# A change to a kernel

A Trainium2 kernel in raw Bass. Each change is traced through the code before it is run; then its result is given, and at the end why.

## The kernel

This version passes the check below. Parts that the changes do not touch are left out, as marked.

~~~python
from contextlib import ExitStack
import concourse.bass as bass
from concourse import mybir
F32 = mybir.dt.float32
I32 = mybir.dt.int32
BF16 = mybir.dt.bfloat16
F16 = mybir.dt.float16
ALU = mybir.AluOpType
ACT = mybir.ActivationFunctionType
X_AXIS = mybir.AxisListType.X
BIG = 1.0e30
TINY = 1.0e-30
# ... lines 13 to 15 left out
class Count:
    def __init__(self, n=0):
        self.n = n
        self.reg = None
        self.per = 0
    def up(self, k=1):
        self.n += k
        return self.at()
    def at(self, ahead=0):
        if self.reg is None:
            return self.n + ahead
        return self.reg * self.per + (self.n + ahead)
    def enter(self, reg, per):
        self.reg, self.per, self.first = reg, per, self.n
    def leave(self, turns):
        assert self.n - self.first == self.per, (self.n - self.first, self.per)
        self.n = self.first + self.per * turns
        self.reg = None
def gnn_kernel(nc, x, src, dst, edge_attr, W_gat, attn_l, attn_r, W_ih, W_hh, b_ih, b_hh,
               lambda_max, cheb_W, cheb_b, src_W, src_b, dst_W, dst_b, attn, weight, beta, out):
    N, D = x.shape
    E = src.shape[0]
    H = attn_l.shape[0]
    P = 128
    NP = 125
    J = N // NP
    T = E // NP
    L = 25
    CH = T // L
    TURNS = (CH - 3) // 2
    HG = D + 1
    C0 = H * HG + H
    C1 = HG + 1
# ... lines 49 to 53 left out
    YROW = CELLS * CELLS * CORNERS * D
# ... lines 55 to 59 left out
    GROUPS = [range(g, min(g + GT, J)) for g in range(0, J, GT)]
    MID = N // 2
    assert MID <= 2048
    BANK = 512
# ... lines 64 to 69 stand in the diff
            return ctx.enter_context(nc.sbuf_tensor(name, shape, dt))
        def sem(name):
            return ctx.enter_context(nc.semaphore(name))
        def dram(name, shape, dt=F32):
            return nc.dram_tensor(name, shape, dt, kind="Internal").ap()
        tab0_dram = dram("tab0_dram", (N, W0))
        tab_cheb_dram = [dram("tab_cheb0_dram", (N, D)), dram("tab_cheb1_dram", (N, D))]
        tab_fsrc_dram = dram("tab_fsrc_dram", (N, D))
# ... lines 78 to 83 stand in the diff
        starts32_dram = dram("starts32_dram", (P * T, D))
        scan0_dram = dram("scan0_dram", (P * T, C0))
# ... lines 86 to 88 left out
        fence = sb("fence", [P, 2])
        same = sb("same", [NP, T])
        ident = sb("ident", [P, P])
        ones = sb("ones", [P, P])
# ... lines 93 to 100 left out
        node_f = sb("node_f", [NP, J])
# ... lines 102 to 111 left out
        rows = sb("rows", [P, 2, L * W0])
        scan = sb("scan", [P, 2, L * C0])
        edges_d = sb("edges_d", [P, T * D])
# ... lines 115 to 125 left out
        small = sb("small", [NP, 4, H])
        X = sb("X", [NP, J, D])
# ... lines 128 to 134 stand in the diff
        work2 = sb("work2", [NP, J, D])
# ... lines 136 to 146 stand in the diff
        w_lr = sb("w_lr", [D, 2 * H])
# ... lines 148 to 152 left out
        w_x = sb("w_x", [D + 1, P])
# ... lines 154 to 159 left out
        ps = ctx.enter_context(nc.psum_tensor("ps", [P, 8, 512], F32))
        consts_made = sem("consts_made")
# ... lines 162 to 164 left out
        weights_loaded = sem("weights_loaded")
        starts_cleared = sem("starts_cleared")
        vec_done = sem("vec_done")
# ... lines 168 to 173 left out
        vec_for_sync = sem("vec_for_sync")
# ... lines 175 to 183 left out
        local_in = sem("local_in")
# ... lines 185 to 190 stand in the diff
        chunk_scanned = sem("chunk_scanned")
        rows_turned = sem("rows_turned")
        scan_stored = [sem("scan_stored0"), sem("scan_stored1")]
        slot_in = [sem(f"slot_in{c}") for c in range(SLOTS)]
        slot_idx_in = [sem(f"slot_idx_in{c}") for c in range(SLOTS)]
# ... lines 196 to 203 left out
        src_grid = src.rearrange("(p t) -> p t", t=T)
# ... lines 205 to 208 left out
        def chunks(eng, counts, step, between=None):
            before = [c.n for c, per in counts]
            step(0, 0, 0)
            step(1, 1, L)
            if between:
                between()
            counts = [(c, c.n - n if per is None else per) for (c, per), n in zip(counts, before)]
            with eng.Fori(0, TURNS) as turn:
                for c, per in counts:
                    c.enter(turn, per)
                step(2, 0, turn * (2 * L) + 2 * L)
                step(3, 1, turn * (2 * L) + 3 * L)
            for c, per in counts:
                c.leave(TURNS)
            step(CH - 1, 0, (CH - 1) * L)
        PASSES = {
            "gat": (tab0_dram, W0, scan0_dram, C0, H),
            "cheb0": (tab_cheb_dram[0], D, scanD_dram, D, 0),
            "cheb1": (tab_cheb_dram[1], D, scanD_dram, D, 0),
            "gatv2": (tab_fsrc_dram, D, scan1_dram, C1, 1),
# ... lines 229 to 234 stand in the diff
            z = [free[:, b * C * L:(b + 1) * C * L].rearrange("p (c t) -> p c t", t=L) for b in range(2)]
# ... lines 236 to 238 left out
        at = 2 * LS * YROW
# ... lines 240 to 253 left out
        with nc.Block() as block:
            @block.sync
            def _(sp):
# ... lines 257 to 263 stand in the diff
                    (att_lr[:, 0, :], attn_l.rearrange("h f -> (h f)").partition_broadcast(D)),
                    (att_lr[:, 1, :], attn_r.rearrange("h f -> (h f)").partition_broadcast(D)),
# ... lines 266 to 289 left out
                for a in range(0, T * D, 2 * L * C0):
                    sp.dma_start(flat[:, a:a + 2 * L * C0], whole).then_inc(starts_cleared, SLOT)
                def store_table(a, t):
                    sp.wait_ge(vec_for_sync, vec_sync.up())
                    sp.dma_start(nodes(a), t).then_inc(table_stored, SLOT)
                def load_edges(a, width, lots):
# ... lines 296 to 301 stand in the diff
                    def step(k, b, t0):
# ... lines 303 to 322 stand in the diff
                store_table(tab_cheb_dram[1], tabf[0:NP, 0:J * D])
                run_pass("cheb1")
# ... lines 325 to 360 left out
            def _(pool):
# ... lines 362 to 364 left out
                fences = Count()
# ... lines 366 to 369 left out
                pool.memset(first_i[:, :], 0).then_inc(consts_made, 1)
                pool.memset(end_i[:, :], 0).then_inc(consts_made, 1)
                pool.memset(start_i[:, :], int(SKIP)).then_inc(consts_made, 1)
                pool.memset(mend_get_i[:, :], 0).then_inc(consts_made, 1)
                pool.memset(mend_put_i[:, :], int(SKIP)).then_inc(consts_made, 1)
# ... lines 375 to 383 stand in the diff
                    (before_pq, ALU.is_gt, 0, 1, -1),
                    (shift, ALU.is_equal, 1, 1, -1),
                ]:
                    pool.affine_select(t[:, :], ones[:, :], [[st, P]], op, 0.0, base=base,
                                       channel_multiplier=cm).then_inc(consts_made, 1)
# ... lines 389 to 397 left out
                def run_pass(name):
                    table, width, scan_dram, C, heads = PASSES[name]
                    n = ORDER.index(name)
                    def step(k, b, t0):
                        pool.wait_ge(idx_in[b], loaded[b].up(SLOT))
                        if k >= 2:
                            pool.wait_ge(rows_used, used.up())
                        if fences.n:
                            pool.wait_ge(fence_done, fences.at())
# ... lines 407 to 413 stand in the diff
                    for b in range(2):
                        pool.wait_ge(scan_stored[b], stored[b].up(SLOT * ((CH + 1 - b) // 2)))
# ... lines 416 to 434 left out
                pool.wait_ge(vec_for_sync, 5)
                scatter_starts(starts32_dram, D)
# ... lines 437 to 442 stand in the diff
                slots_used = Count()
# ... lines 444 to 450 left out
                with pool.Fori(0, CH - 1) as turn:
                    for c in idx_n:
                        c.enter(turn, SLOT)
                    slots_used.enter(turn, SLOTS)
                    for c in range(SLOTS):
                        pool.wait_ge(slot_idx_in[c], idx_n[c].up(SLOT))
                        pool.wait_ge(slot_used, slots_used.up())
                        gather_slot(c)
                for c in idx_n:
                    c.leave(CH - 1)
                slots_used.leave(CH - 1)
                pool.wait_ge(vec_for_sync, 7)
                scatter_starts(starts32_dram, D)
                pool.wait_ge(table_stored, tables.up(2 * SLOT))
                gather(first_row[:, 0:D], tab_xn_dram, first_i[:, 0:1], first_in)
                run_pass("agnn")
            @block.tensor
            def _(pe):
                operand, group, copied = Count(), Count(), Count()
                def in_groups(product, groups=GROUPS):
                    for tiles in groups:
                        n = group.n
                        if n >= 2:
                            pe.wait_ge(group_copied, n - 1)
                        for a, j in enumerate(tiles):
                            ins = product(ps[:, n % 2, :], a, j)
                        ins.then_inc(group_in_psum, 1)
                        group.up()
                def all_copied():
# ... lines 480 to 487 stand in the diff
# ... lines 488 to 490 left out
                    for h in range(heads):
                        ins = pe.matmul(ps[0:NP, 6, h * NP:(h + 1) * NP], ones[0:NP, 0:NP], diag[:, h, :],
# ... lines 493 to 495 left out
                    for h in range(heads):
                        ins = pe.transpose(ps[0:NP, 7, h * NP:(h + 1) * NP], cross[:, h * NP:(h + 1) * NP],
# ... lines 498 to 505 left out
                def sum_into_sources():
                    hot, act_hot, part = Count(), Count(), Count()
                    def turn_of(begin, end):
                        for c in range(SLOTS):
                            pe.wait_ge(parts_ready, part.up())
                            for t in range(LS):
# ... lines 512 to 515 left out
                                for at in range(0, N, BANK):
                                    n = min(BANK, N - at)
                                    ins = pe.matmul(ps[0:3 * D, at // BANK, 0:n], parts[:, c, t, :],
# ... lines 519 to 522 left out
                    with pe.Fori(0, CH - 2) as turn:
                        part.enter(turn, SLOTS)
                        act_hot.enter(turn, len(ACT_HOT))
                        hot.enter(turn, L - len(ACT_HOT))
                        turn_of(False, False)
# ... lines 528 to 538 stand in the diff
                pe.wait_ge(vec_for_pe, operand.up())
# ... lines 540 to 556 left out
                in_groups(lambda bank, a, j: pe.transpose(bank[:, a * NP:(a + 1) * NP], aggn[:, j, :],
                                                          ident[0:NP, 0:NP]))
# ... lines 559 to 565 stand in the diff
                mend("cheb1")
# ... lines 567 to 570 left out
                in_groups(lambda bank, a, j: pe.matmul(bank[0:D, a * NP:(a + 1) * NP], w_cheb[:, :],
# ... lines 572 to 578 stand in the diff
                in_groups(lambda bank, a, j: pe.transpose(bank[0:D, a * NP:(a + 1) * NP], X[:, j, :],
# ... lines 580 to 591 left out
            def _(act):
                group, arg, value = Count(), Count(), Count()
                def copy_groups(place, source, func=ACT.Copy, groups=GROUPS):
                    for tiles in groups:
                        bank = ps[:, group.n % 2, :]
# ... lines 597 to 603 left out
                def columns(tiles):
# ... lines 605 to 610 stand in the diff
                        act.wait_ge(scan_stored[b], stored[b].at())
# ... lines 612 to 615 left out
                def softmax_pass(name):
# ... lines 617 to 623 stand in the diff
                            keep.rearrange("p (h g) t -> p h g t", g=HG)[:, :, :, 1:L],
                            rw[:, b, 0, 0:heads, 1:L].unsqueeze(2).broadcast_to([NP, heads, HG, L - 1]),
                            ACT.Copy).then_inc(keep_ready, 1)
                        to, of, maxima = turn_rows(k, b, C, z[b])
# ... lines 628 to 640 stand in the diff
                        nc.scalar.activation(keep[:, :, 1:L],
                                             samec[:, b, 1:L].unsqueeze(1).broadcast_to([NP, D, L - 1]),
                                             ACT.Copy).then_inc(act_for_vec, 1)
# ... lines 644 to 651 stand in the diff
                apply(ACT.Sqrt, nodew[:, 4, :])
# ... lines 653 to 671 left out
                for j in range(J):
# ... lines 673 to 678 left out
                    for v in range(CELLS):
                        for a in range(2):
                            ins = nc.scalar.activation(
                                to[:, v, :, a, :].rearrange("p u (b c) -> p u b c", b=2),
                                made_[:, a:a + CELLS, v:v + 2, :], ACT.Copy)
                    ins.then_inc(group_copied, 1)
# ... lines 685 to 690 stand in the diff
                            if (c, t) not in ACT_HOT:
                                continue
                            if half.n:
                                act.wait_ge(act_onehot_ready, half.at())
# ... lines 695 to 715 left out
            def _(vec):
# ... lines 717 to 726 left out
                def settle():
                    vec.wait_ge(vec_done, own.up())
# ... lines 729 to 734 left out
                vec.memset(smallT[D:D + 1, :], 1.0)
# ... lines 736 to 742 stand in the diff
                vec.tensor_copy(base_f[:, :], base_i[0:NP, :])
                vec.tensor_copy(ends[:, 1:2], dst_i[:, T - 1:T]).then_inc(vec_done, 1)
                settle()
                for i in range(2):
                    ins = vec.tensor_scalar(diag[:, i, :], ident[0:NP, 0:NP], ends[:, i:i + 1], None, ALU.mult)
# ... lines 748 to 754 stand in the diff
                vec.tensor_copy(w_ihT[:, :], ps[:, 2, 0:3 * D])
                for h in range(H):
                    ins = vec.tensor_copy(w_gatBD[h * D:(h + 1) * D, h * D:(h + 1) * D],
                                          ps[h * D:(h + 1) * D, 2, 3 * D:4 * D])
                ins.then_inc(vec_for_pe, 1)
# ... lines 760 to 789 left out
                settle()
# ... lines 791 to 796 stand in the diff
                vec.tensor_copy(tab[0:NP, :, 0:D], X[:, :, :])
                vec.tensor_copy(scat[0:NP, :, 0:H], lr[:, :, H:2 * H])
                vec.tensor_copy(tab[0:NP, :, D:W0], lr).then_inc(vec_for_sync, 1)
                flat = work[:, :, :].rearrange("p j c -> p (j c)")[:, 0:T]
                vec.tensor_scalar(flat, dst_i[:, :], ends[:, 0:1], None, ALU.is_equal).then_inc(vec_done, 1)
# ... lines 802 to 840 left out
                def fill_edges(width, at, filled=vec_done):
# ... lines 842 to 844 left out
                    vec.tensor_copy(ed[:, 0, :], first_row[0:NP, at:at + width]).then_inc(vec_done, 1)
                    settle()
                    for c in range(width):
                        ins = vec.tensor_tensor_scan(ed[:, :, c], same[:, :], ed[:, :, c], 0.0, ALU.mult, ALU.add)
# ... lines 849 to 854 stand in the diff
# ... lines 855 to 862 left out
                def softmax_pass(name, logits):
                    table, width, scan_dram, C, heads = PASSES[name]
                    z, keep, n = scan_views(name)
# ... lines 866 to 872 stand in the diff
                        for h in range(heads):
                            ins = vec.tensor_tensor_scan(mrun[:, b, h, 1:L + 1], brk[:, :], logit[:, h, :],
                                                         mrun[:, 1 - b, h, L:L + 1], ALU.add, ALU.max)
                        ins.then_inc(vec_done, 1)
                        settle()
                        m_now, m_before = mrun[:, b, 0:heads, 1:L + 1], mrun[:, b, 0:heads, 0:L]
                        vec.tensor_tensor(rw[:, b, 1, 0:heads, :], logit[:, 0:heads, :], m_now, ALU.subtract)
                        vec.tensor_tensor(rw[:, b, 0, 0:heads, :], m_before, m_now, ALU.subtract).then_inc(vec_done, 1)
                        settle()
                        vec.tensor_tensor(rw[:, b, 0, 0:heads, :], rw[:, b, 0, 0:heads, :],
                                          brk[:, :].unsqueeze(1).broadcast_to([NP, heads, L]), ALU.add)\
                            .then_inc(vec_for_act, 1)
                        zh = z[b].rearrange("p (h g) t -> p h g t", g=HG)
                        vec.wait_ge(act_for_vec, act_n.up())
                        w = rw[:, b, 1, 0:heads, :]
                        vec.tensor_tensor(zh[:, :, 0:D, :], w.unsqueeze(2).broadcast_to([NP, heads, D, L]),
                                          r[:, :, 0:D].rearrange("p t f -> p f t").unsqueeze(1)
                                          .broadcast_to([NP, heads, D, L]), ALU.mult).then_inc(rows_used, 1)
                        vec.tensor_copy(zh[:, :, D, :], w).then_inc(vec_done, 1)
                        settle()
                        used.up()
                        if scanned.n:
                            vec.wait_ge(chunk_scanned, scanned.at())
                        for h in range(heads):
                            one_head = slice(h * HG, (h + 1) * HG)
                            ins = vec.scalar_tensor_tensor(z[b][:, one_head, 0], z[1 - b][:, one_head, L - 1],
                                                           rw[:, b, 0, h, 0:1], z[b][:, one_head, 0],
                                                           ALU.mult, ALU.add)
                        ins.then_inc(vec_done, 1)
# ... lines 902 to 909 stand in the diff
                    ins.then_inc(vec_for_pe, 1)
# ... lines 911 to 949 left out
                def sum_pass(name):
                    z, keep, n = scan_views(name)
                    start_scans(name)
# ... lines 953 to 967 stand in the diff
                    a = agg[0:NP, :, 0:heads * HG].rearrange("p j (h g) -> p j h g", g=HG)
# ... lines 969 to 997 left out
# ... lines 998 to 1003 stand in the diff
                    vec.tensor_tensor(logit[:, :, :], r[:, :, D:D + H].rearrange("p t h -> p h t"), ed, ALU.add)\
# ... lines 1005 to 1034 left out
                settle()
# ... lines 1036 to 1041 stand in the diff
                settle()
                vec.scalar_tensor_tensor(aggn[:, :, D:2 * D], work[:, :, :], scal[:, 3:4], work2[:, :, :],
                                         ALU.mult, ALU.add).then_inc(vec_done, 1)
# ... lines 1045 to 1050 stand in the diff
                vec.scalar_tensor_tensor(work2[:, :, :], aggn[:, :, D:2 * D], scal[:, 6:7], X[:, :, :],
                                         ALU.mult, ALU.subtract).then_inc(vec_done, 1)
                settle()
                vec.scalar_tensor_tensor(aggn[:, :, 2 * D:3 * D], work[:, :, :], scal[:, 5:6], work2[:, :, :],
                                         ALU.mult, ALU.add).then_inc(vec_for_pe, 1)
# ... lines 1056 to 1061 stand in the diff
                    vec.tensor_tensor(prod[:, :, :], r, ed, ALU.add).then_inc(vec_done, 1)
# ... lines 1063 to 1111 left out
                def spline_turn(t0, first):
# ... lines 1113 to 1119 left out
                    for c in range(SLOTS):
# ... lines 1121 to 1140 left out
                        for t in range(LS):
# ... lines 1142 to 1146 left out
                            if not first or c:
                                vec.wait_ge(onehot_used, hot_used.at())
                            vec.tensor_scalar(hots[t], nodes16[:, :], srcc[:, c, t:t + 1], None, ALU.is_equal)\
# ... lines 1150 to 1155 stand in the diff
                        [(c, SLOT * LS) for c in slot_n]
# ... lines 1157 to 1178 left out
                vec.tensor_tensor(scat[0:NP, :, :], X[:, :, :], over(per_node(RN), D), ALU.mult)\
                    .then_inc(vec_for_sync, 1)
                vec.wait_ge(vec_for_sync, 7)
                vec.tensor_tensor(work[:, :, :], scat[0:NP, :, :], scat[0:NP, :, :], ALU.mult).then_inc(vec_done, 1)
                settle()
# ... lines 1184 to 1189 stand in the diff
                    vec.tensor_tensor(prod[:, :, :], r[:, :, 0:D], ed, ALU.mult).then_inc(vec_done, 1)
# ... lines 1191 to 1241 left out
    shape = inputs["x"].shape
# ... lines 1243 to 1246 left out
~~~

## The check

Each version is built for the chip and then run in the instruction-level simulator with its race detector on. The run must end, and the outputs must be finite and agree with the reference within bounds. A version can fail by a data race, a semaphore race, a deadlock, NaN or inf, wrong values, a read of memory that it has not written, or a refusal by the build. The simulator fills memory that was never written with NaN and refuses most reads of bytes that still belong to an earlier tile.

## Change 1, to the kernel above

~~~diff
--- before.py
+++ after.py
@@ -64,6 +64,9 @@
     LS = 5
     SLOTS = L // LS
     ACT_HOT = [(c, t) for c in range(SLOTS) for t in range(LS) if t == 4]
+    PG = 4
+    PE_COLS = 2 * PG
+    DMA_COLS = L - PE_COLS
     SLOT = 16
     with ExitStack() as ctx:
         def sb(name, shape, dt=F32):
@@ -78,6 +81,7 @@
         tab_fdst_dram = dram("tab_fdst_dram", (N, D))
         tab_y_dram = dram("tab_y_dram", (N * CELLS * CELLS, CORNERS * D))
         cell_dram = dram("cell_dram", (E,), I32)
+        srcT_dram = dram("srcT_dram", (T, NP), F16)
         tab_x3_dram = dram("tab_x3_dram", (N, HG))
         tab_xn_dram = dram("tab_xn_dram", (N, D))
         starts4_dram = dram("starts4_dram", (P * T, H))
@@ -128,7 +132,7 @@
         agg = sb("agg", [P, J, C0])
         aggn = sb("aggn", [NP, J, P])
         bigT = sb("bigT", [P, J * NP])
-        smallT = sb("smallT", [D + 1, J * NP])
+        smallT = sb("smallT", [P, J * NP])
         tab = sb("tab", [P, J, W0])
         scat = sb("scat", [P, J, D])
         work = sb("work", [NP, J, D])
@@ -136,11 +140,14 @@
         rden = sb("rden", [NP, J, H])
         first_row = sb("first_row", [P, W0])
         attr = sb("attr", [NP, T, 2])
-        src_i = sb("src_i", [NP, T], I32)
         src_f = sb("src_f", [NP, T])
         srcc = sb("srcc", [NP, SLOTS, LS])
         srcc_neg = sb("srcc_neg", [NP, SLOTS, LS])
         nodes16 = sb("nodes16", [NP, N], F16)
+        node_c = sb("node_c", [NP, J])
+        src16 = sb("src16", [P, 2, PE_COLS * NP], F16)
+        three = sb("three", [P, 2, PG * NP], BF16)
+        stacks = sb("stacks", [P, D + HG + D + H], BF16)
         stack3 = sb("stack3", [3 * D, D])
         w_gat = sb("w_gat", [D, P])
         att_lr = sb("att_lr", [D, 2, P])
@@ -185,6 +192,17 @@
         agg_in = sem("agg_in")
         idx_in = [sem("idx_in0"), sem("idx_in1")]
         rows_in = [sem("rows_in0"), sem("rows_in1")]
+        srcT_made = sem("srcT_made")
+        srcT_turned = sem("srcT_turned")
+        srcT_ready = sem("srcT_ready")
+        srcT_stored = sem("srcT_stored")
+        src16_in = [sem("src16_in0"), sem("src16_in1")]
+        source_hots_ready = sem("source_hots_ready")
+        parts_gathered = sem("parts_gathered")
+        parts_copied = sem("parts_copied")
+        rows_gathered = sem("rows_gathered")
+        rows_filled = sem("rows_filled")
+        nodes16_made = sem("nodes16_made")
         fence_done = sem("fence_done")
         rows_used = sem("rows_used")
         keep_ready = sem("keep_ready")
@@ -229,6 +247,25 @@
             "agnn": (tab_x3_dram, HG, scan1_dram, C1, 1),
         }
         ORDER = list(PASSES)
+        GATHERED = {name: HG if name == "agnn" else D + H if name == "gat" else D for name in PASSES}
+        STACKS = {D: stacks[0:3 * D, 0:D], HG: stacks[0:3 * HG, D:D + HG],
+                  D + H: stacks[0:3 * (D + H), D + HG:2 * D + HG + H]}
+        def table_parts(name):
+            w = GATHERED[name]
+            return nodes16[:, :].bitcast(BF16)[:, 0:J * 3 * w].rearrange("p (j c) -> p j c", j=J)
+        def flat2(t):
+            return t[0:NP, :, :].rearrange("p a b -> p (a b)")
+        def source_hots(name):
+            if name == "gat":
+                lots = [flat2(agg), flat2(aggn), bigT[0:NP, :], edges_d[0:NP, T * H + 3 * H * HG * L:],
+                        flat2(work), flat2(work2)]
+            elif name in ("cheb0", "cheb1"):
+                lots = [edges_d[0:NP, :]]
+            else:
+                lots = [flat2(agg), flat2(aggn), smallT[0:NP, :], scan[0:NP, 0, L * C1:], scan[0:NP, 1, L * C1:]]
+            n = PG * NP
+            cut = [a.bitcast(BF16)[:, i * n:(i + 1) * n] for a in lots for i in range(2 * a.shape[1] // n)]
+            return cut[0:J], cut[J:2 * J]
         def scan_views(name):
             C = max(PASSES[name][4], 0) * HG or D
             free = edges_d[0:NP, T * H:] if name == "gat" else bigT[0:NP, :]
@@ -257,7 +294,7 @@
                 vec_sync, scanned = Count(), Count()
                 gathered = [Count(), Count()]
                 sp.dma_start(dst_i[:, :], dst_grid).then_inc(graph_loaded, SLOT)
-                sp.dma_start(src_i[:, :], src_grid).then_inc(weights_loaded, SLOT)
+                sp.dma_start(src_f[:, :].bitcast(I32), src_grid).then_inc(weights_loaded, SLOT)
                 sp.dma_start(X[:, :, :].rearrange("p j c -> p (j c)"), nodes(x)).then_inc(x_loaded, SLOT)
                 for t, a in [
                     (w_gat[:, :], W_gat),
@@ -296,6 +333,7 @@
                     sp.wait_ge(scattered, lots * SLOT)
                     sp.dma_start(edges_d[:, 0:T * width], a.rearrange("(p t) c -> p (t c)", t=T))\
                         .then_inc(edges_in, SLOT)
+                hots_n = Count()
                 def run_pass(name, between=None):
                     table, width, scan_dram, C, heads = PASSES[name]
                     grid = scan_dram.rearrange("(p t) c -> p (t c)", t=T)
@@ -303,20 +341,32 @@
                         if gathered[b].n or k >= 2:
                             sp.wait_ge(rows_in[b], gathered[b].at())
                         sp.dma_start(idx[0:NP, b, :], src_grid[:, bass.ds(t0, L)]).then_inc(idx_in[b], SLOT)
-                        gathered[b].up(SLOT * L)
+                        gathered[b].up(SLOT * DMA_COLS)
+                        if hots_n.n and k == 0:
+                            sp.wait_ge(source_hots_ready, hots_n.at())
+                        if k >= 2:
+                            sp.wait_ge(source_hots_ready, hots_n.at(-2))
+                        hots_n.up(2)
+                        sp.dma_start(src16[0:NP, b, :], srcT_dram[bass.ds(t0 + DMA_COLS, PE_COLS), :]
+                                     .rearrange("t p -> (t p)").partition_broadcast(NP)).then_inc(src16_in[b], SLOT)
                         if k >= 2:
                             store(b, t0 - 2 * L)
                     def store(b, t0):
                         sp.wait_ge(rows_turned, scanned.up())
                         sp.dma_start(grid[:, bass.ds(t0 * C, L * C)], scan[:, b, 0:L * C])\
                             .then_inc(scan_stored[b], SLOT)
-                    chunks(sp, [(gathered[0], SLOT * L), (gathered[1], SLOT * L), (scanned, 2)], step,
+                    chunks(sp, [(gathered[0], None), (gathered[1], None), (scanned, 2), (hots_n, 4)], step,
                            between)
                     store(1, (CH - 2) * L)
                     store(0, (CH - 1) * L)
                 tabf = tab[:, :, :].rearrange("p j c -> p (j c)")
                 scatf = scat[:, :, :].rearrange("p j c -> p (j c)")
+                sp.wait_ge(srcT_ready, 1)
+                TP = T // 5
+                sp.dma_start(srcT_dram.rearrange("(i t) p -> t i p", t=TP),
+                             src16[0:TP, 0, 0:5 * NP].rearrange("t (i p) -> t i p", i=5)).then_inc(srcT_stored, SLOT)
                 store_table(tab0_dram, tabf[0:NP, :])
+                sp.wait_ge(srcT_stored, SLOT)
                 run_pass("gat", lambda: load_edges(starts4_dram, H, J))
                 store_table(tab_cheb_dram[0], tabf[0:NP, 0:J * D])
                 run_pass("cheb0")
@@ -375,9 +425,7 @@
                 pool.memset(idx[:, :, :], 0).then_inc(consts_made, 1)
                 pool.iota(node_i[:, :], [[1, J]], base=0, channel_multiplier=J).then_inc(consts_made, 1)
                 pool.iota(base_i[:, :], [[1, 1]], base=0, channel_multiplier=T).then_inc(consts_made, 1)
-                pool.iota(nodes16[:, :], [[1, N]], base=-MID, channel_multiplier=0,
-                          allow_small_or_imprecise_dtypes=True).then_inc(consts_made, 1)
-                pool.wait_ge(consts_made, 11)
+                pool.wait_ge(consts_made, 10)
                 for t, op, base, cm, st in [
                     (ident, ALU.is_equal, 0, 1, -1),
                     (before_qp, ALU.is_gt, 0, -1, 1),
@@ -407,7 +455,7 @@
                         pool.tensor_tensor(fence[:, b:b + 1], ones[:, 0:1], ones[:, 1:2], ALU.add)\
                             .then_inc(fence_done, 1)
                         fences.up()
-                        for t in range(L):
+                        for t in range(DMA_COLS):
                             gather(rows[:, b, t * width:(t + 1) * width], table, idx[:, b, t:t + 1], rows_in[b])
                     chunks(pool, [(loaded[0], SLOT), (loaded[1], SLOT), (used, 2), (fences, 2)], step)
                     used.up(2)
@@ -437,6 +485,8 @@
                 pool.wait_ge(table_stored, tables.up(2 * SLOT))
                 gather(first_row[:, 0:D], tab_fdst_dram, first_i[:, 0:1], first_in)
                 run_pass("gatv2")
+                pool.iota(nodes16[:, :], [[1, N]], base=-MID, channel_multiplier=0,
+                          allow_small_or_imprecise_dtypes=True).then_inc(nodes16_made, 1)
                 for b in range(2):
                     pool.wait_ge(products_stored[b], SLOT * ((J // LS + 1 - b) // 2))
                 idx_n = [Count() for c in range(SLOTS)]
@@ -480,8 +530,36 @@
                     pe.wait_ge(group_copied, group.n)
                 def tile_T(t, j):
                     return t[:, j * NP:(j + 1) * NP]
+                hots_n, filled = Count(), Count()
+                def gather_rows(name):
+                    w = GATHERED[name]
+                    hots_, table_ = source_hots(name), table_parts(name)
+                    n = PG * NP
+                    def step(k, b, t0):
+                        for g in range(2):
+                            if hots_n.n >= 2 or k >= 1:
+                                pe.wait_ge(parts_copied, hots_n.at(-1))
+                            pe.wait_ge(source_hots_ready, hots_n.up())
+                            for j in range(J):
+                                ins = pe.matmul(ps[0:3 * w, 2 + g, 0:n], table_[:, j, :], hots_[g][j],
+                                                start=(j == 0), stop=(j == J - 1))
+                            ins.then_inc(parts_gathered, 1)
+                        if filled.n and k == 0:
+                            pe.wait_ge(rows_filled, filled.at())
+                        if k >= 2:
+                            pe.wait_ge(rows_filled, filled.at(-1))
+                        filled.up()
+                        for g in range(2):
+                            pe.wait_ge(parts_copied, hots_n.at(g - 1))
+                            for i in range(PG):
+                                at = (g * PG + i) * w
+                                ins = pe.matmul(ps[0:NP, 4 + b, at:at + w], three[0:3 * w, g, i * NP:(i + 1) * NP],
+                                                STACKS[w], start=True, stop=True)
+                        ins.then_inc(rows_gathered, 1)
+                    chunks(pe, [(hots_n, 4), (filled, 2)], step)
                 def mend(name):
                     table, width, scan_dram, C, heads = PASSES[name]
+                    gather_rows(name)
                     if heads == 0:
                         pe.wait_ge(rows_turned, (ORDER.index(name) + 1) * CH)
                         pe.matmul(ps[0:NP, 6, 0:C], carry_qp[:, :], scan[0:NP, 0, (L - 1) * C:L * C],
@@ -528,11 +606,17 @@
                     for n in (part, act_hot, hot):
                         n.leave(CH - 2)
                     turn_of(False, True)
-                pe.wait_ge(consts_made, 15)
+                pe.wait_ge(consts_made, 14)
                 pe.wait_ge(weights_loaded, SLOT * (18 + KU))
                 pe.transpose(ps[:, 2, 0:3 * D], w_ih[:, :], ident[0:3 * D, 0:3 * D])
                 pe.transpose(ps[:, 2, 3 * D:4 * D], w_gat[:, :], ident[0:D, 0:D])
                 pe.transpose(ps[0:D, 3, 0:3 * D], w_hh[:, :], ident[0:3 * D, 0:3 * D]).then_inc(pe_for_vec, 1)
+                pe.wait_ge(srcT_made, 1)
+                TP = T // 5
+                for i in range(5):
+                    ins = pe.transpose(ps[0:TP, 6 + i // 4, i % 4 * NP:(i % 4 + 1) * NP],
+                                       src_f[:, i * TP:(i + 1) * TP], ident[0:NP, 0:NP])
+                ins.then_inc(srcT_turned, 1)
                 pe.wait_ge(x_loaded, SLOT)
                 in_groups(lambda bank, a, j: pe.transpose(bank[0:D, a * NP:(a + 1) * NP], X[:, j, :],
                                                           ident[0:NP, 0:NP]))
@@ -559,7 +643,7 @@
                 all_copied()
                 def gates(bank, a, j):
                     pe.matmul(bank[0:NP, a * P:(a + 1) * P], tile_T(bigT, j), w_agg[:, :], start=True, stop=False)
-                    return pe.matmul(bank[0:NP, a * P:(a + 1) * P], tile_T(smallT, j), w_x[:, :],
+                    return pe.matmul(bank[0:NP, a * P:(a + 1) * P], tile_T(smallT, j)[0:D + 1, :], w_x[:, :],
                                      start=False, stop=True)
                 in_groups(gates)
                 mend("cheb0")
@@ -572,7 +656,7 @@
                                                        bigT[0:3 * D + 1, j * NP:(j + 1) * NP],
                                                        start=True, stop=True))
                 all_copied()
-                in_groups(lambda bank, a, j: pe.matmul(bank[0:NP, a * 2 * D:(a + 1) * 2 * D], tile_T(smallT, j),
+                in_groups(lambda bank, a, j: pe.matmul(bank[0:NP, a * 2 * D:(a + 1) * 2 * D], tile_T(smallT, j)[0:D + 1, :],
                                                        w_sd[:, :], start=True, stop=True))
                 mend("gatv2")
                 pe.wait_ge(vec_for_pe, operand.up())
@@ -605,6 +689,32 @@
                     return slice(tiles[0] * NP, (tiles[-1] + 1) * NP)
                 scanned, stored = Count(), [Count(), Count()]
                 gathered = [Count(), Count()]
+                filled, used = Count(), Count()
+                def copy_gathered(k, b, name):
+                    width, w = PASSES[name][1], GATHERED[name]
+                    for g in range(2):
+                        if filled.n or k >= 1:
+                            act.wait_ge(rows_gathered, filled.at())
+                        parts_n.up()
+                        act.wait_ge(parts_gathered, parts_n.at())
+                        nc.scalar.activation(three[0:3 * w, g, :], ps[0:3 * w, 2 + g, 0:PG * NP], ACT.Copy)\
+                            .then_inc(parts_copied, 1)
+                    if filled.n and k == 0:
+                        act.wait_ge(rows_used, filled.at())
+                    if k >= 2:
+                        act.wait_ge(rows_used, filled.at(-1))
+                    act.wait_ge(rows_gathered, filled.up())
+                    nc.scalar.activation(
+                        rows[0:NP, b, DMA_COLS * width:L * width].rearrange("p (t c) -> p t c", c=width)[:, :, 0:w],
+                        ps[0:NP, 4 + b, 0:PE_COLS * w].rearrange("p (t c) -> p t c", c=w), ACT.Copy)\
+                        .then_inc(rows_filled, 1)
+                parts_n = Count()
+                def ahead(name, step):
+                    def both(k, b, t0):
+                        step(k, b, t0)
+                        if k < CH - 1:
+                            copy_gathered(k + 1, 1 - b, name)
+                    return both
                 def turn_rows(k, b, C, z):
                     act.wait_ge(chunk_scanned, scanned.up())
                     if stored[b].n or k >= 2:
@@ -617,7 +727,7 @@
                     table, width, scan_dram, C, heads = PASSES[name]
                     z, keep, n = scan_views(name)
                     def step(k, b, t0):
-                        gathered[b].up(SLOT * L)
+                        gathered[b].up(SLOT * DMA_COLS)
                         apply(ACT.Exp, rw[:, b, :, 0:heads, :])
                         act.wait_ge(act_for_vec, value.at())
                         nc.scalar.activation(
@@ -628,13 +738,16 @@
                         nc.scalar.activation(maxima, mrun[:, b, 0:heads, 1:L + 1].rearrange("p h t -> p t h"),
                                              ACT.Copy)
                         nc.scalar.activation(to, of, ACT.Copy).then_inc(rows_turned, 1)
+                    copy_gathered(0, 0, name)
                     chunks(act, [(arg, 2), (value, 2), (scanned, 2), (stored[0], SLOT), (stored[1], SLOT),
-                                 (gathered[0], SLOT * L), (gathered[1], SLOT * L)], step)
+                                 (gathered[0], SLOT * DMA_COLS), (gathered[1], SLOT * DMA_COLS),
+                                 (filled, 2), (parts_n, 4)], ahead(name, step))
                     apply(ACT.Exp, cross[:, 0:heads * NP + heads])
                 def sum_pass(name):
                     z, keep, n = scan_views(name)
                     def step(k, b, t0):
-                        act.wait_ge(rows_in[b], gathered[b].up(SLOT * L))
+                        act.wait_ge(rows_in[b], gathered[b].up(SLOT * DMA_COLS))
+                        act.wait_ge(rows_filled, filled.at())
                         nc.scalar.activation(z[b], rows[0:NP, b, 0:L * D].rearrange("p (t c) -> p c t", c=D),
                                              ACT.Copy).then_inc(rows_used, 1)
                         act.wait_ge(vec_for_act, arg.up())
@@ -644,8 +757,10 @@
                         value.up()
                         to, of, _ = turn_rows(k, b, D, z[b])
                         nc.scalar.activation(to, of, ACT.Copy).then_inc(rows_turned, 1)
+                    copy_gathered(0, 0, name)
                     chunks(act, [(arg, 2), (value, 2), (scanned, 2), (stored[0], SLOT), (stored[1], SLOT),
-                                 (gathered[0], SLOT * L), (gathered[1], SLOT * L)], step)
+                                 (gathered[0], SLOT * DMA_COLS), (gathered[1], SLOT * DMA_COLS),
+                                 (filled, 2), (parts_n, 4)], ahead(name, step))
                 def layer_norm():
                     apply(ACT.Sqrt, nodew[:, 7, :])
                 copy_groups(lambda tiles: smallT[0:D, columns(tiles)], lambda bank, n: bank[0:D, 0:n * NP])
@@ -685,6 +800,8 @@
                 sources, half, hot_used = Count(), Count(), Count(-L)
                 def one_hots(first):
                     act.wait_ge(sources_ready, sources.up())
+                    if first:
+                        act.wait_ge(nodes16_made, 1)
                     for c in range(SLOTS):
                         for t in range(LS):
                             hot_used.up()
@@ -736,7 +853,7 @@
                 vec.memset(same[:, 0:1], 0.0).then_inc(vec_done, 1)
                 settle()
                 vec.wait_ge(graph_loaded, SLOT)
-                vec.wait_ge(consts_made, 15)
+                vec.wait_ge(consts_made, 14)
                 vec.tensor_copy(ends[:, 0:1], dst_i[:, 0:1])
                 vec.tensor_copy(first_i[0:NP, :], dst_i[:, 0:1])
                 vec.tensor_copy(node_f[:, :], node_i[0:NP, :])
@@ -748,7 +865,14 @@
                 ins.then_inc(vec_for_pe, 1)
                 vec.tensor_tensor(same[:, 1:T], dst_i[:, 1:T], dst_i[:, 0:T - 1], ALU.is_equal)
                 vec.wait_ge(weights_loaded, SLOT * (18 + KU))
-                vec.tensor_scalar(src_f[:, :], src_i[:, :], -float(MID), None, ALU.add)
+                vec.tensor_scalar(src_f[:, :], src_f[:, :].bitcast(I32), -float(MID), None, ALU.add)\
+                    .then_inc(srcT_made, 1)
+                vec.tensor_scalar(node_c[:, :], node_f[:, :], -float(MID), None, ALU.add)
+                for w in STACKS:
+                    vec.tensor_tensor(STACKS[w], ident[0:3 * w, 0:w], ident[0:3 * w, w:2 * w], ALU.add)\
+                        .then_inc(vec_done, 1)
+                    settle()
+                    vec.tensor_tensor(STACKS[w], STACKS[w], ident[0:3 * w, 2 * w:3 * w], ALU.add)
                 for i in range(3):
                     vec.tensor_copy(stack3[i * D:(i + 1) * D, :], ident[i * D:(i + 1) * D, i * D:(i + 1) * D])
                 vec.wait_ge(pe_for_vec, pe_n.up())
@@ -791,6 +915,10 @@
                 vec.tensor_copy(row_of[0:NP, :], per_node(ROW)).then_inc(vec_for_pool, 1)
                 vec.wait_ge(pe_for_vec, pe_n.up())
                 vec.tensor_copy(w_agg[:, 0:3 * D], ps[:, 5, 0:3 * D])
+                TP = T // 5
+                vec.wait_ge(srcT_turned, 1)
+                vec.tensor_copy(src16[0:TP, 0, 0:4 * NP], ps[0:TP, 6, 0:4 * NP])
+                vec.tensor_copy(src16[0:TP, 0, 4 * NP:5 * NP], ps[0:TP, 7, 0:NP]).then_inc(srcT_ready, 1)
                 vec.wait_ge(x_loaded, SLOT)
                 vec.wait_ge(pe_for_vec, pe_n.up())
                 lr = ps[0:NP, 3, 0:J * 2 * H].rearrange("p (j c) -> p j c", j=J)
@@ -849,6 +977,40 @@
                     ins.then_inc(filled, 1)
                     if filled is vec_done:
                         settle()
+                hots_n, filled = Count(), Count()
+                src16_n = [Count(), Count()]
+                def make_source_hots(k, b, name):
+                    hots_ = source_hots(name)
+                    vec.wait_ge(src16_in[b], src16_n[b].up(SLOT))
+                    for g in range(2):
+                        if hots_n.n >= 2 or k >= 1:
+                            vec.wait_ge(parts_gathered, hots_n.at(-1))
+                        for j in range(J):
+                            ins = vec.tensor_scalar(hots_[g][j], src16[0:NP, b, g * PG * NP:(g + 1) * PG * NP],
+                                                    node_c[:, j:j + 1], None, ALU.is_equal)
+                        ins.then_inc(source_hots_ready, 1)
+                        hots_n.up()
+                def begin_pass(name, table_):
+                    w = GATHERED[name]
+                    rest = scan[0:NP, 1, 0:J * w].rearrange("p (j c) -> p j c", j=J)
+                    high, mid, low = (table_parts(name)[:, :, i * w:(i + 1) * w] for i in range(3))
+                    vec.tensor_copy(high, table_).then_inc(vec_done, 1)
+                    settle()
+                    vec.tensor_tensor(rest, table_, high, ALU.subtract).then_inc(vec_done, 1)
+                    settle()
+                    vec.tensor_copy(mid, rest).then_inc(vec_done, 1)
+                    settle()
+                    vec.tensor_tensor(rest, rest, mid, ALU.subtract).then_inc(vec_done, 1)
+                    settle()
+                    vec.tensor_copy(low, rest)
+                    make_source_hots(0, 0, name)
+                def ahead(name, step):
+                    def both(k, b, t0):
+                        if k < CH - 1:
+                            make_source_hots(k + 1, 1 - b, name)
+                        step(k, b, t0)
+                    return both
+                HOT_COUNTS = [(hots_n, 4), (filled, 2), (src16_n[0], SLOT), (src16_n[1], SLOT)]
                 def start_scans(name):
                     z, keep, n = scan_views(name)
                     vec.memset(z[1][:, :, L - 1:L], 0.0)
@@ -866,7 +1028,8 @@
                     start_scans(name)
                     def step(k, b, t0):
                         r = rows[0:NP, b, 0:L * width].rearrange("p (t w) -> p t w", w=width)
-                        vec.wait_ge(rows_in[b], gathered[b].up(SLOT * L))
+                        vec.wait_ge(rows_in[b], gathered[b].up(SLOT * DMA_COLS))
+                        vec.wait_ge(rows_filled, filled.up())
                         vec.tensor_scalar(brk[:, :], same[:, bass.ds(t0, L)], -1.0, BIG, ALU.add, ALU.mult)
                         logits(r, t0)
                         vec.tensor_copy(mrun[:, b, 0:heads, 0:1], mrun[:, 1 - b, 0:heads, L:L + 1])
@@ -902,8 +1065,8 @@
                         settle()
                         vec.wait_ge(keep_ready, kept.up())
                         scan_chunk(z, keep, b)
-                    chunks(vec, [(gathered[0], SLOT * L), (gathered[1], SLOT * L), (own, None), (act_n, 2),
-                                 (kept, 2), (used, 2), (scanned, 2)], step)
+                    chunks(vec, [(gathered[0], SLOT * DMA_COLS), (gathered[1], SLOT * DMA_COLS), (own, None), (act_n, 2),
+                                 (kept, 2), (used, 2), (scanned, 2)] + HOT_COUNTS, ahead(name, step))
                     for h in range(heads):
                         ins = vec.tensor_scalar(diag[:, h, :], ident[0:NP, 0:NP], mrun[:, 0, h, L:L + 1], None,
                                                 ALU.mult)
@@ -953,15 +1116,16 @@
                     def step(k, b, t0):
                         vec.tensor_scalar(samec[:, b, :], same[:, bass.ds(t0, L)], 1.0, None, ALU.mult)\
                             .then_inc(vec_for_act, 1)
-                        gathered[b].up(SLOT * L)
+                        gathered[b].up(SLOT * DMA_COLS)
+                        filled.up()
                         vec.wait_ge(act_for_vec, act_n.up())
                         vec.wait_ge(chunk_scanned, scanned.at())
                         vec.scalar_tensor_tensor(z[b][:, :, 0], z[1 - b][:, :, L - 1], samec[:, b, 0:1],
                                                  z[b][:, :, 0], ALU.mult, ALU.add).then_inc(vec_done, 1)
                         settle()
                         scan_chunk(z, keep, b)
-                    chunks(vec, [(gathered[0], SLOT * L), (gathered[1], SLOT * L), (own, None), (act_n, 2),
-                                 (scanned, 2)], step)
+                    chunks(vec, [(gathered[0], SLOT * DMA_COLS), (gathered[1], SLOT * DMA_COLS), (own, None), (act_n, 2),
+                                 (scanned, 2)] + HOT_COUNTS, ahead(name, step))
                     used.up(CH)
                     finish_sums()
                 def divide(heads):
@@ -998,6 +1162,7 @@
                 used, kept = Count(), Count()
                 tabD = tab[:, :, :].rearrange("p j c -> p (j c)")[0:NP, 0:J * D].rearrange("p (j c) -> p j c", c=D)
                 tabG = tab[:, :, :].rearrange("p j c -> p (j c)")[0:NP, 0:J * HG].rearrange("p (j c) -> p j c", c=HG)
+                begin_pass("gat", tab[0:NP, :, 0:D + H])
                 fill_edges(H, D + H)
                 def gat_logits(r, t0):
                     ed = edges_d[0:NP, bass.ds(t0 * H, L * H)].rearrange("p (t h) -> p h t", h=H)
@@ -1036,6 +1201,7 @@
                 layer_norm()
                 vec.tensor_copy(aggn[:, :, 0:D], X[:, :, :])
                 vec.tensor_tensor(tabD, X[:, :, :], over(per_node(DINV), D), ALU.mult).then_inc(vec_for_sync, 1)
+                begin_pass("cheb0", tabD)
                 sum_pass("cheb0")
                 vec.tensor_tensor(work[:, :, :], agg[0:NP, :, 0:D], over(per_node(DSOME), D), ALU.mult)
                 vec.tensor_scalar(work2[:, :, :], X[:, :, :], scal[:, 4:5], None, ALU.mult).then_inc(vec_done, 1)
@@ -1045,6 +1211,7 @@
                 settle()
                 vec.tensor_tensor(tabD, aggn[:, :, D:2 * D], over(per_node(DINV), D), ALU.mult)\
                     .then_inc(vec_for_sync, 1)
+                begin_pass("cheb1", tabD)
                 sum_pass("cheb1")
                 vec.memset(bigT[3 * D:3 * D + 1, :], 1.0)
                 vec.tensor_tensor(work[:, :, :], agg[0:NP, :, 0:D], over(per_node(DSOME), D), ALU.mult)
@@ -1056,6 +1223,8 @@
                 vec.wait_ge(group_copied, group_n.up(3 * len(GROUPS)))
                 vec.tensor_copy(tabD, aggn[:, :, 0:D]).then_inc(vec_for_sync, 1)
                 vec.tensor_copy(scat[0:NP, :, :], aggn[:, :, D:2 * D]).then_inc(vec_for_sync, 1)
+                vec.wait_ge(vec_for_sync, 5)
+                begin_pass("gatv2", tabD)
                 fill_edges(D, 0)
                 def gatv2_logits(r, t0):
                     ed = edges_d[0:NP, bass.ds(t0 * D, L * D)].rearrange("p (t c) -> p t c", c=D)
@@ -1150,6 +1319,7 @@
                                 .then_inc(onehot_ready, 1)
                 slots_n, made, act_made = Count(), Count(), Count()
                 before = own.n
+                vec.wait_ge(nodes16_made, 1)
                 spline_turn(0, True)
                 with vec.Fori(0, CH - 1) as turn:
                     per_turn = [(slots_n, SLOTS), (made, L - len(ACT_HOT)), (act_made, len(ACT_HOT)), (hot_used, L), (own, own.n - before)] + \
@@ -1184,6 +1354,7 @@
                 vec.tensor_reduce(per_node(TMP), work[:, :, :], X_AXIS, ALU.add).then_inc(vec_done, 1)
                 settle()
                 vec.tensor_scalar(per_node(SELF), per_node(TMP), scal[:, 1:2], None, ALU.mult)
+                begin_pass("agnn", tabG)
                 fill_edges(D, 0)
                 def agnn_logits(r, t0):
                     ed = edges_d[0:NP, bass.ds(t0 * D, L * D)].rearrange("p (t c) -> p t c", c=D)
~~~

### Trace

**Step 1. The hunks in order.**
- Constants: PG=4, PE_COLS=8, DMA_COLS=17.
- DRAM `srcT_dram` (T, NP) F16.
- `smallT` grows to P partitions.
- `src_i` is removed. `node_c`, `src16`, `three`, `stacks` are added.
- Eleven new semaphores.
- `table_parts` (inside `nodes16`) and `source_hots` (inside agg, aggn, bigT, smallT, work, work2, edges_d, scan).
- SP: `src_f` is loaded as I32; `src16` loads per chunk; `srcT` store; `hots_n`.
- Pool: the `nodes16` iota moves after gatv2, counts go 11 to 10 and 15 to 14, and 17 gathers are issued per chunk.
- PE: `gather_rows` on banks 2 to 5; five transposes into banks 6 and 7; `smallT` slices.
- ACT: `copy_gathered`, `ahead`, a `nodes16_made` wait.
- Vector: `src_f`, `node_c`, `STACKS`, the `src16` fill, `make_source_hots`, `begin_pass`, and calls before all five passes.

**Step 2. Shapes.** `w_gatBD[h*D...]` and `w_gat` [D, P] suggest H*D=128; with D=32, H=4: 3*(D+H)=108 ≤ 128 partitions. `PG*NP`=500 fp32 fits one bank, and 8*36=288 fits banks 4 and 5. `table_parts` needs J*3*36=108J of 125J. N and E are not printed, so whether `cut` has 2J pieces cannot be formed.

**Step 3. The source transposes.** `src_f[:, i*TP:(i+1)*TP]` lands at rows t of ps 6 or 7. The vector engine waits `srcT_turned` 1, fills `src16[0:TP, 0]` and raises `srcT_ready`. SP waits it, stores with `"(i t) p -> t i p"`, then waits `srcT_stored` 16 before `run_pass("gat")`. Row i*TP+t is right. Values are bounded by MID ≤ 2048, exact in F16. `nodes16_made` guards both readers of the iota, vector and ACT.

**Step 4. PE and ACT handshakes, k=0, 1, 2.** At k=0 of gat there is no `parts_copied` wait, the two hot waits are 1 and 2, and the second loop waits `parts_copied` 1 then 2.
At k=1, g=0 `hots_n.n`=2, so the wait is 1: the copy out of bank 2 is done. At g=1 the wait is 2, for bank 3.
At k=2 bank 4 waits `rows_filled` ≥ 2-1=1, the first fill. ACT rewrites `three` after `rows_gathered` ≥ k, and rows slot 0 at k=2 after `rows_used` ≥ 1. These close.

**Step 5. Can it deadlock?** ACT makes copies 0, then k+1 after each step: 1+2+2*TURNS=CH. The vector engine makes hots k+1 before step k, waiting on `parts_gathered` of chunk k, which needs ACT's copy of chunk k-1. That copy follows ACT step k-2, whose vector half is already done. SP's `source_hots_ready` wait at k is `hots_n.at(-2)`=2k-2, the hots of chunk k-2. Per-turn counts 4, 2, 2 match. No cycle shows.

**Step 6. Numbers.** high, mid and low split fp32 into three bf16 parts; each one-hot product picks a single part, bf16 in `three` keeps it, and `STACKS` adds the three. In gat, rows columns D+H onward of the eight PE columns stay unwritten by this path; the printed reads take 0:D and D:D+H.

**Step 7. `begin_pass` and what it reads.** Its first instruction is `vec.tensor_copy(high, table_)`, with no wait in front. Who wrote `table_`, and has that write landed?
- gatv2: `tabD` is copied with an increment of `vec_for_sync`, `scat` likewise, then `vec.wait_ge(vec_for_sync, 5)`. The increments are gat 1, cheb0 2, cheb1 3, then 4 and 5, so this wait covers `tabD`.
- gat: `tab` is written far earlier, with settles shown before the pass.
- cheb0: `vec.tensor_tensor(tabD, X[:, :, :], over(per_node(DINV), D), ALU.mult).then_inc(vec_for_sync, 1)` and, on the very next line, `begin_pass("cheb0", tabD)`. The hunk is contiguous, so nothing is hidden between them.

So at cheb0 the copy reads all of `tabD` straight after the instruction that writes it. No vector wait on `vec_for_sync` ≥ 2 exists there, and the first `settle()` inside `begin_pass` comes after the copy.

**Step 8. Does queue order close that?** Both instructions are on VectorE. The Trainium skill's VectorE page says the drain between operations does not make a same-engine read-after-write safe: with no semaphore between two consecutive operations, a copy of the tail of the just-written tile saw stale columns. The kernel itself keeps a `settle()` between dependent vector steps, and its `vec.wait_ge(vec_for_sync, 7)` before rereading `scat` does the same. Nothing orders the cheb0 pair.

**Step 9. cheb1.** `vec.tensor_tensor(tabD, aggn[:, :, D:2 * D], ...).then_inc(vec_for_sync, 1)` is followed at once by `begin_pass("cheb1", tabD)`. It is the same unordered pair, needing `vec_for_sync` ≥ 3, which is not awaited.

**Step 10. Remaining places.** In `begin_pass` the `rest` view is `scan[0:NP, 1, ...]`. The start-clearing DMAs, with a step of 2*L*C0, match the size of `scan`, so `whole` may be `scan`; its definition and any vector wait on `starts_cleared` are left out, so this stays undecided. `begin_pass("agnn", tabG)` follows a `settle()`, and the write of `tabG` is left out. The `STACKS` in-place sum is settled after its first add. In gatv2, `smallT` hots come after `group_copied` for all groups. The Pool iota over `nodes16` follows the gatv2 scan stores, which follow the gather products through `rows_filled` and `rows_turned`. These add no earlier certain fault.

**Step 11. Weighing.** The handshakes across engines hold. The certain fault is the unordered write and read of `tabD` on the vector queue at cheb0, repeated at cheb1; it is there on every schedule. The possible `scan` conflict in gat would be of the same class. The forecast is that the race detector reports a data race, at the latest on `tabD` when cheb0 begins.

Verdict before the run: it fails with a data race (chance of passing: 6 in 100).

### Result

The version failed with a data race.

~~~text
RaceCondition: Single-core race (core 0)
WRITE(scan) without proper synchronization with prior op READ(scan) that updates starts_cleared to 48, but this WRITE only waited on starts_cleared >= 0. The prior op is SDMA packets on HWDGE queue of SP (qSPDynamicHW) engines 0,1,2,3,4,5,6,7,8,9,10,11,12,13,14,15 (#26 on engine 0).
Prior Instruction I-79 :  SP DMACopy out=[dt.float32@starts32_dram_set+6800:[[13600, 128], [1, 6800]]] in=[dt.float32@scan_set:[[6800, 128], [1, 6800]]] queue=qSPDynamicHW mode=Copy oob_is_err=True cce_op=AluOpType.bypass single_packet=False ant_dge_precooked=True  update:S[starts_cleared]+=16
Current Instruction I-7016 : DVE TensorTensor wait:S[vec_done]>=20 out=[dt.float32@scan_set+3400:[[6800, 125], [1, 900]]] in=[dt.float32@tab_set:[[1000, 125], [40, 25], [1, 36]], dt.bfloat16@nodes16_set:[[3125, 125], [108, 25], [1, 36]]] op=AluOpType.subtract  update:S[vec_done]++1
~~~

## Trying a fix

The prior op is the SP DMA that copies all 6800 columns of `scan` into `starts32_dram` from column 6800. It is the second turn of the printed clearing loop and brings `starts_cleared` to 48. The current instruction is VectorE's first subtract in `begin_pass("gat", ...)`. It writes `rest`, 900 columns of `scan` from 3400 on, and has waited for no count of `starts_cleared`. Step 10 left this pair undecided; the change set it off by borrowing `scan` before the first pass. The repair must hold that write until all three clears, 3 * SLOT, have read `scan`; the wait belongs before the gat call alone, since no printed line clears again. Steps 7 to 9 name another missing wait, for `tabD` at cheb0 and cheb1. Counts 2 and 3 of `vec_for_sync` supply it.

~~~diff
--- before.py
+++ after.py
@@ -1163,4 +1163,5 @@
                 tabD = tab[:, :, :].rearrange("p j c -> p (j c)")[0:NP, 0:J * D].rearrange("p (j c) -> p j c", c=D)
                 tabG = tab[:, :, :].rearrange("p j c -> p (j c)")[0:NP, 0:J * HG].rearrange("p (j c) -> p j c", c=HG)
+                vec.wait_ge(starts_cleared, 3 * SLOT)
                 begin_pass("gat", tab[0:NP, :, 0:D + H])
                 fill_edges(H, D + H)
@@ -1202,4 +1203,5 @@
                 vec.tensor_copy(aggn[:, :, 0:D], X[:, :, :])
                 vec.tensor_tensor(tabD, X[:, :, :], over(per_node(DINV), D), ALU.mult).then_inc(vec_for_sync, 1)
+                vec.wait_ge(vec_for_sync, 2)
                 begin_pass("cheb0", tabD)
                 sum_pass("cheb0")
@@ -1212,4 +1214,5 @@
                 vec.tensor_tensor(tabD, aggn[:, :, D:2 * D], over(per_node(DINV), D), ALU.mult)\
                     .then_inc(vec_for_sync, 1)
+                vec.wait_ge(vec_for_sync, 3)
                 begin_pass("cheb1", tabD)
                 sum_pass("cheb1")
~~~

Count 48 is reached by the last printed clear, and SP issues it before it waits for `srcT_ready`, so the new wait should close the `scan` race without a cycle. The waits for 2 and 3 match the printed increments of `vec_for_sync` and cover `tabD`. The main risk is a further race that the first one hid, in the buffers lent to the one-hots or around the spline part, where many lines are left out. A pass is somewhat likelier than not. Chance of passing: 62 in 100.

The patched version passed the check.

The run confirms that the wait for 48 cures the race on `scan`; the patched version was not run on a chip. That the first of the "three clears" also reads `scan` is a guess, since its line is left out. No run tested the waits for `tabD` at cheb0 and cheb1 alone. The patch takes back nothing of the change: it only makes the vector engine wait for the clears before the gat pass, and for its own writes of `tabD` before cheb0 and cheb1.

## Why change 1 failed

The deciding rule rests on the DMA page of the Trainium skill: only the full semaphore count means that all of a DMA's data has landed, and by then its reads of the source are complete too. Before the change `begin_pass` did not exist. What orders the later turned writes of `scan` after the clearing stands in left-out lines.

A chip has the same hazard: a late read would put table remainders where `starts32_dram` should be cleared. Whether timing would ever expose it was not run.

The trace in hindsight. The forecast reached the outcome by a wrong cause: steps 7 to 9 and 11 rest on `tabD` at cheb0, while the message names `scan` in gat, which comes first. Step 10 found the right pair and left it "undecided", because `whole` and any vector wait on `starts_cleared` are not printed; the result settles that doubt.

Step 11, "The handshakes across engines hold", is false: the one between SP's clearing DMA and the vector engine was missing.

Step 7 on gat, "with settles shown before the pass", leans on left-out lines: no executed settle is printed between the write of `tab` and the pass. Step 1's "Eleven new semaphores" is one short: the hunk adds eleven names, but `src16_in` holds two, so there are twelve; nothing rests on it.

The cheb0 and cheb1 pairs were never run unordered past the first race.

To carry over. When a change borrows an idle buffer as scratch, list every earlier access to it, a DMA that reads it as a source of zeros included, and find what orders the new write after each. For a DMA a wait for its full semaphore count does it, on the writing engine or on another engine whose later work the write is ordered after.
